# A change to a kernel

A Trainium2 kernel in raw Bass. Each change is traced through the code before it is run; then its result is given, and at the end why.

## The inputs

The reference program's inputs, by name, type and shape:

~~~text
x: float32 [4, 512, 512]
fside_BxSxS_0: float32 [4, 512, 512]
cond_512: float32 [4, 128]
L0_cond_w: float32 [512]
L0_cond_u: float32 [512]
L0_ffn_rms_weight: float32 [512]
L0_ffn_router_w: float32 [512, 8]
L0_ffn_w_gate: float32 [8, 512, 256]
L0_ffn_w_up: float32 [8, 512, 256]
L0_ffn_w_down: float32 [8, 256, 512]
L0_ffn_sw_gate: float32 [512, 256]
L0_ffn_sw_up: float32 [512, 256]
L0_ffn_sw_down: float32 [256, 512]
L1_cond_w: float32 [512]
L1_cond_u: float32 [512]
L1_ffn_gate_w: float32 [32, 512]
L1_ffn_w1: float32 [32, 512, 352]
L1_ffn_w2: float32 [32, 352, 512]
L1_ffn_w3: float32 [32, 512, 352]
L1_ffn_sw1: float32 [512, 704]
L1_ffn_sw2: float32 [704, 512]
L1_ffn_sw3: float32 [512, 704]
~~~

## The kernel

This version passes the check below. Parts that the changes do not touch are left out, as marked.

~~~python
from contextlib import ExitStack
import concourse.bass as bass
from concourse import mybir
P = 128
T = 2048
D = 512
NT = T // P
ROWS = T + 512
CAP = 512
F32 = mybir.dt.float32
F16 = mybir.dt.float16
I32 = mybir.dt.int32
# ... lines 13 to 16 left out
XS = 8.0
WS = 64.0
UN = 1.0 / (XS * WS)
E30 = 10686474581524.463
EXPERTS = (8, 32)
TOPK = (2, 6)
INNER = (256, 352)
NKS = (2, 3)
# ... lines 25 to 30 stand in the diff
    if n < R0:
        return "shared", 0, n
    if n < S1:
        return "routed", 0, n - R0
    if n < R1:
# ... lines 36 to 38 left out
    what, l, j = kind(n)
# ... lines 40 to 42 left out
def xslot(n):
    what, l, j = kind(n)
    if l == 0:
        return n
    return S1 + j // 2 if what == "shared" else 71 + j
# ... lines 48 to 54 stand in the diff
        for c in range(3):
            out.append((0, e, c * 1024, 1024, e * 3072 + c * 1024, "pool" if 3 <= len(out) < 15 or len(out) % 2 else "dve"))
# ... lines 57 to 70 stand in the diff
def gate_step(i):
    return min(i + 5, 15) if i < 12 else 16
def stages():
    done = dict(load=0, hi=0, lo=0)
    def loads(n, upto):
        for _ in range(n):
# ... lines 77 to 80 left out
    def splits(n, low=True):
        for _ in range(n):
# ... lines 83 to 91 left out
    def weights(n, upto):
        for _ in range(n):
            yield from loads(2, upto)
            yield from splits(1)
            yield from loads(2, upto)
# ... lines 97 to 325 left out
        yield from splits(1, low=False)
# ... lines 327 to 465 left out
    for j in range(3):
        yield "gather", R1 + j
    yield from shared(31, "gu")
    yield from shared(29, "down")
# ... lines 470 to 501 stand in the diff
    for n in range(NBLK):
        o, _, last = finished(n)
        if last:
            how = "add" if n >= R1 or n < R0 else "store"
            had[how, o % 4] = had.get((how, o % 4), 0) + 1
            out.append((how, had[how, o % 4]))
    return out
OUT = outputs()
def build(nc, xtok, fT, cst, svec, cond, rout, gatew, W0, W1, Y1):
    with ExitStack() as ctx:
        ctx.enter_context(nc.allow_low_precision(reason="sums of at most 16 ones are exact in float16"))
        def sb(name, shape, dt=F32):
            return ctx.enter_context(nc.sbuf_tensor(name, shape, dt))
        def sem(name):
            return ctx.enter_context(nc.semaphore(name))
        X = [nc.dram_tensor(f"xrows{l}", [ROWS, D + 32 * l], F32, kind="Internal").ap() for l in range(2)]
# ... lines 518 to 522 left out
        psG = [[ctx.enter_context(nc.psum_tensor(f"psG{a}{c}", [P, 512], F32)) for c in range(2)] for a in range(2)]
        psX = ctx.enter_context(nc.psum_tensor("psX", [P, 512], F32))
        psH = ctx.enter_context(nc.psum_tensor("psH", [P, 512], F32))
        psO = [ctx.enter_context(nc.psum_tensor(f"psO{a}", [P, 512], F32)) for a in range(2)]
# ... lines 527 to 541 left out
        Whi = sb("Whi", [P, 9 * 3072], F16)
        Wlo = sb("Wlo", [P, 9 * 3072], F16)
# ... lines 544 to 548 left out
        FD = [sb(f"wkFD{i}", [P, 512]) for i in range(2)]
        FN = [sb(f"wkFN{i}", [P, 512]) for i in range(2)]
        RT = [sb(f"RT{i}", [P, 4, 512]) for i in range(2)]
# ... lines 552 to 558 stand in the diff
        X1 = [K[0], K[1], EU[0], EU[1], EK, EKV]
        PK = [[FD[0], FN[0]], [FD[1], FN[1]]]
        WSL = sb("WSL", [P, 8])
        H32 = [sb(f"H32{i}", [P, 384]) for i in range(2)]
        HSall = sb("HS", [P, 1536], F16)
# ... lines 564 to 574 left out
        OH = sb("OH", [P, 4 * 6 * 32])
# ... lines 576 to 590 left out
        le = sb("le", [P, 39, 8], F16)
        pos1 = le[:, :, :].rearrange("p j e -> p (j e)")[:, 0:256].bitcast(F32)
        wk0 = sb("wk0", [P, NT, 2])
# ... lines 594 to 602 stand in the diff
        d_x = [sem(f"d_x{i}") for i in range(6)]
        d_y = [sem(f"d_y{i}") for i in range(6)]
        d_pick = [sem(f"d_pick{i}") for i in range(2)]
        d_first = sem("d_first")
# ... lines 607 to 612 stand in the diff
        d_base = [sem(f"d_base{i}") for i in range(2)]
        d_back = [sem(f"d_back{i}") for i in range(8)]
        d_store = [sem(f"d_store{i}") for i in range(4)]
        d_add = [sem(f"d_add{i}") for i in range(4)]
        s_zero, s_c16, s_cs0, s_cs1, s_dec, s_one, s_gain, s_exw, s_half, s_rms, s_rw = (sem(n) for n in (
            "s_zero", "s_c16", "s_cs0", "s_cs1", "s_dec", "s_one", "s_gain", "s_exw", "s_half", "s_rms", "s_rw"))
        (k_ekr, k_eu, k_min, k_ekv, k_fd, k_fn, k_gd, k_gn, k_sd, k_sn, k_den, k_euv, k_num, k_rec, k_out,
         k_turned, k_rt) = (sem(n) for n in (
             "k_ekr", "k_eu", "k_min", "k_ekv", "k_fd", "k_fn", "k_gd", "k_gn", "k_sd", "k_sn", "k_den", "k_euv",
             "k_num", "k_rec", "k_out", "k_turned", "k_rt"))
        f_part, f_x1, f_tanh, f_gate, f_sq, f_var, f_pow, f_turned, f_ht, f_hi, f_lo, f_lgm, f_lg = (sem(n) for n in (
            "f_part", "f_x1", "f_tanh", "f_gate", "f_sq", "f_var", "f_pow", "f_turned", "f_ht", "f_hi", "f_lo", "f_lgm", "f_lg"))
        r_sub, r_ex, r_et, r_mask, r_wd, r_red, r_pos, r_posr, r_hot, r_tab, r_idx, r_cnt, r_cni, r_exp, r_wk, r_sl = (
            sem(n) for n in ("r_sub", "r_ex", "r_et", "r_mask", "r_wd", "r_red", "r_pos", "r_posr", "r_hot", "r_tab",
                             "r_idx", "r_cnt", "r_cni", "r_exp", "r_wk", "r_sl"))
        v_link = sem("v_link")
        w_scl, w_hi, w_lov, w_lop = (sem(n) for n in ("w_scl", "w_hi", "w_lov", "w_lop"))
# ... lines 630 to 635 stand in the diff
        def unit(n):
            l, b = BATCHES[n // 4]
            return l, b, n % 4
        def tile(f):
            return divmod(f, NT)
        def low(k):
            who, count = low_count(k)
            return (w_lov if who == "dve" else w_lop), count
        def last_pieces(n):
            what, l, j = kind(n)
            if l == 0:
                ks = range(3) if what == "shared" else range(3, 27)
            else:
                m = j % 2 if what == "shared" else 2 + j // 4
                ks = range(27 + 4 * m, 31 + 4 * m)
            return sorted({PIECES[k][5]: k for k in ks}.values())
        def staged(k):
            l, e, c0, cw, at, who = PIECES[k]
            if k in AHEAD:
                m = AHEAD.index(k)
                to = AHEAD_AT[m // 2]
                return (Whi, Wlo)[m % 2][:, to:to + 2 * cw].bitcast(F32), d_ahead[m], 16
            m = RING.index(k)
            return ST[m % 2][:, 0:cw], d_w[m % 2], 16 * (m // 2 + 1)
# ... lines 660 to 666 left out
        def bank(o):
            return 0 if S1 <= o < 71 else o % 2
# ... lines 669 to 672 left out
        def landed(eng, o):
            how, count = OUT[o]
            eng.wait_ge((d_store if how == "store" else d_add)[o % 4], 16 * count)
        def place_of(z):
            if z < 11:
                return XSp[(z + 2) % 4][:, :, :].rearrange("p x c -> p (x c)")
            if z == 11:
# ... lines 680 to 696 stand in the diff
            else:
                x_there(eng, z)
        def x_free(eng, z):
            if z < S1:
                eng.wait_ge(b_gu, z + 1)
# ... lines 702 to 708 stand in the diff
            return psX if n < KX else psG[0][1]
        def f_bank(f):
            return psG[0][1] if f < 11 or f in (12, 14) else psX
        def f_room(f):
            return OT[:, 0:512] if f in (11, 13, 15) else HT32[:, :]
        def hs(n):
            l = kind(n)[1]
            return HS[l][n % 3 if l == 0 else n % 2]
        def h_bank(n):
            return psX if R0 - 1 <= n < S1 and n % 2 else psH
        def h_free(eng, n):
# ... lines 720 to 725 stand in the diff
            return 4 * i // 16 * 4 + 4 if l == 0 else (24 + i // 4 * 4 + 4 if i < 8 else 32)
        block = ctx.enter_context(nc.Block())
        @block.sync
        def _(eng):
            def setup(_):
                for dst, src in ((C[:, :], cst), (sv[:, :], svec), (cnd[:, :, :], cond),
                                 (rw[0][:, :, :], rout), (rw[1][:, :, :], gatew)):
                    S.dma_start(dst, src).then_inc(d_const, 16)
            def dummies(_):
                eng.wait_ge(s_zero, 1)
                for k in range(4):
                    rows = slice(T + P * k, T + P * k + P)
                    for dst, w in ((X[0], D), (X[1], D + 32), (Y1, D)):
                        S.dma_start(dst[rows, :], zero[:, 0:w]).then_inc(d_zero, 16)
            def first(g):
                S.dma_start(Y0[g * 256:g * 256 + 256, :], xtok[g * 256:g * 256 + 256, :]).then_inc(d_first, 16)
            def k_load(n):
# ... lines 743 to 746 left out
                S.dma_start(K[n % 2][:, :], fT[c * P:c * P + P, b * 512:b * 512 + 512]).then_inc(d_k[n % 2], 16)
            def k_store(bb):
                b = BATCHES[bb][1]
                eng.wait_ge(k_rt, 4 * bb + 4)
                S.dma_start(BASE[(b - 2) * 512:(b - 1) * 512, :].rearrange("(q p) c -> p q c", p=P),
                            RT[b % 2][:, :, :]).then_inc(d_base[b % 2], 16)
            def k_back(i):
                eng.wait_ge(f_gate, NT + i - 8 + 1)
                eng.wait_ge(k_rt, 32)
                S.dma_start(RT[i // 4 % 2][:, i % 4, :], BASE[(i - 8) * P:(i - 7) * P, :]).then_inc(d_back[i - 8], 16)
            def x_load(f):
                if f >= 6:
                    eng.wait_ge(f_turned, f - 5)
                    eng.wait_ge(f_lo, f - 5)
                if f == 4:
                    eng.wait_ge(d_zero, 16 * 12)
                S.dma_start(XR[f % 6], xtok[f * P:f * P + P, :]).then_inc(d_x[f % 6], 16)
            def y_load(i):
# ... lines 765 to 770 left out
                S.dma_start(X1[i % 6][:, :], Y0[i * P:i * P + P, :]).then_inc(d_y[i % 6], 16)
            def row(f):
                l, i = tile(f)
                eng.wait_ge(f_lo, f + 1)
                S.dma_start(X[l][i * P:i * P + P, 0:D],
                            place_of(i if l == 0 else S1 + i).bitcast(F32)).then_inc(d_row[f % 6], 16)
            def x_turn(z):
# ... lines 778 to 791 stand in the diff
                if b < 0:
                    return
                eng.wait_ge(r_wd, b + 1)
                S.dma_start(X[1][b * 512:b * 512 + 512, D:D + 32].rearrange("(q p) e -> p q e", p=P),
                            Wd[b % 2][:, :, :]).then_inc(d_gatew[b % 2], 16)
            def w_load(k):
                l, e, c0, cw, at, who = PIECES[k]
                if k not in AHEAD and k >= 2:
                    eng.wait_ge(*low(RING[RING.index(k) - 2]))
                if k in AHEAD and l == 1:
                    eng.wait_ge(b_down, R0 + {24576: 0, 0: NT, 3072: 2 * NT}[AHEAD_AT[AHEAD.index(k) // 2]])
                at, there, count = staged(k)
                S.dma_start(at, WD[l][e][:, c0:c0 + cw]).then_inc(there, 16)
            def down(n):
                what, l, j = kind(n)
                o, first, last = finished(n)
                if what == "shared" and l == 1 and last:
                    i = j // 2
                    eng.wait_ge(b_outv, shared_of(o))
                    S.dma_start(Y[l][i * P:i * P + P, :], OB[o % 4][:, :]).then_inc(d_store[o % 4], 16)
                if what == "routed" and l == 0:
                    eng.wait_ge(b_outa, routed_of(o))
                    S.dma_start(SL[j * P:j * P + P, :], OB[o % 4][:, :]).then_inc(d_store[o % 4], 16)
            def end(_):
                for k in range(4):
                    eng.wait_ge(d_add[k], 16 * max(c for o, (w, c) in enumerate(OUT) if w == "add" and o % 4 == k))
# ... lines 818 to 825 left out
        def _(eng):
            def k_mul(n):
# ... lines 828 to 830 left out
                G.tensor_tensor(EKV[:, :], EK[:, :], K[n % 2][:, :], ALU.mult).then_inc(k_ekv, 1)
            def k_num_(n):
# ... lines 833 to 836 left out
                G.tensor_tensor(FN[n % 2][:, :], FN[n % 2][:, :], EU[n % 2][:, :], ALU.add).then_inc(k_num, 1)
            def f_var_(f):
# ... lines 839 to 841 left out
                G.tensor_tensor(sm[:, f, 2:3], sm[:, f, 1:2], half[:, :], ALU.pow).then_inc(f_pow, 1)
            def w_lo(k):
# ... lines 844 to 854 stand in the diff
                    for f in range(NT * l + 10, NT * l + 16):
                        eng.wait_ge(d_row[f % 6], 16 * rows_stored(f))
# ... lines 857 to 878 stand in the diff
                if what == "shared" and l == 0:
                    eng.wait_ge(b_out0, n + 1)
                    eng.wait_ge(d_first, 16 * (j // 2 + 1))
                    G.dma_start(Y0[j * P:j * P + P, :], OB[o % 4][:, :], accum_op=ALU.add).then_inc(d_add[o % 4], 16)
                if what == "shared" or l == 0:
                    return
                eng.wait_ge(b_outa, routed_of(o))
# ... lines 886 to 888 left out
                G.indirect_dma_start(
                    out=Y1[:, :], out_offset=bass.IndirectOffsetOnAxis(ap=idx[1][:, j:j + 1], axis=0),
                    in_=OB[o % 4][:, :], in_offset=None, compute_op=ALU.add).then_inc(d_add[o % 4], 16)
            def pick(i):
# ... lines 893 to 899 left out
                for k in range(2):
                    G.indirect_dma_start(
                        out=PK[i % 2][k][:, :], out_offset=None, in_=SL[:, :],
                        in_offset=bass.IndirectOffsetOnAxis(ap=sl0[:, 2 * i + k:2 * i + k + 1], axis=0)
# ... lines 904 to 909 left out
        def _(eng):
# ... lines 911 to 928 left out
            def k_fwd(n):
                l, b, c = unit(n)
                gain = dcg[:, l, c, b:b + 1]
# ... lines 932 to 966 left out
            def f_sq_(f):
# ... lines 968 to 970 left out
                A.activation(squares[:, 0:512], XR[f % 6], ACT.Square, accum_out=sm[:, f, 0:1]).then_inc(f_sq, 1)
            def f_hi_(f):
# ... lines 973 to 985 left out
                A.activation(place_of(z)[:, 0:512], XR[f % 6], ACT.Copy,
                             scale=sm[:, f, 2:3] if l == 0 else XS).then_inc(f_hi, 1)
            def f_turn(f):
                eng.wait_ge(f_turned, f + 1)
                if f >= 1:
                    eng.wait_ge(f_lgm, f - 1 if 11 <= f < NT else f)
                A.copy(f_room(f), f_bank(f)[:, :]).then_inc(f_ht, 1)
            def r_top(g):
# ... lines 994 to 996 left out
                A.activation(ex[:, :, 0:E], ex[:, :, 0:E], ACT.Exp).then_inc(r_ex, 1)
                if l == 0:
                    A.activation(et[:, :, 0:K_], et[:, :, 0:K_], ACT.Exp).then_inc(r_et, 1)
            def w_hi_(k):
                l, e, c0, cw, at, who = PIECES[k]
                st, there, count = staged(k)
                hi = Whi[:, at:at + cw]
                eng.wait_ge(there, count)
# ... lines 1005 to 1011 stand in the diff
                    for j in AHEAD[4:6] + AHEAD[8:]:
                        eng.wait_ge(*low(j))
                if spare(k) is not None:
                    eng.wait_ge(b_down, spare(k) + 1)
# ... lines 1016 to 1022 left out
                else:
                    op = A.activation(st if who == "pool" else hi, st, ACT.Copy, scale=WS)
                if who == "pool":
                    op.then_inc(w_scl, 1)
                    eng.wait_ge(w_scl, low_count(k)[1])
                    A.copy(hi, st).then_inc(w_hi, 1)
                else:
# ... lines 1030 to 1037 stand in the diff
                eng.wait_ge(b_gu, n + 1)
                if n >= 2:
                    eng.wait_ge(b_ht, n - 1)
                A.activation(H32[a][:, 0:F], psG[a][0][:, 0:F], ACT.Tanh, scale=0.5 * UN).then_inc(b_tanh, 1)
            def h_turn(n):
# ... lines 1043 to 1045 left out
                if l == 0:
                    if n >= 3:
                        eng.wait_ge(b_down, n - 2)
                    A.activation(hs(n)[:, 0, 0:w], bank_[:, 0:w], ACT.Copy, scale=-1.0).then_inc(b_hshi, 1)
# ... lines 1050 to 1055 stand in the diff
                A.activation(hs(n)[:, 1, 0:w], h_bank(n)[:, 0:w], ACT.Copy, scale=-1.0).then_inc(b_hslo, 1)
            def down(n):
                what, l, j = kind(n)
# ... lines 1059 to 1061 left out
                eng.wait_ge(b_down, n + 1)
                if o >= 4:
                    landed(eng, o - 4)
                if what == "shared":
                    A.activation(OB[o % 4][:, :], psO[bank(o)][:, :], ACT.Copy, scale=UN).then_inc(b_out0, 1)
                    return
                scale = UN
                if l == 1:
                    eng.wait_ge(b_wsl, j + 1)
                    scale = WSL[:, n % 8:n % 8 + 1]
# ... lines 1072 to 1078 stand in the diff
        @block.vector
        def _(eng):
            links = [0]
            def after(op):
                links[0] += 1
                op.then_inc(v_link, 1)
                eng.wait_ge(v_link, links[0])
            def setup(_):
# ... lines 1087 to 1093 left out
                V.tensor_scalar(rmsw[:, :], sv[:, 16:20], WS, None, ALU.mult).then_inc(s_rms, 1)
# ... lines 1095 to 1097 left out
                V.tensor_reduce(cs[:, 0, 0:4], cnd[:, :, :], AX_X, ALU.add).then_inc(s_cs0, 1)
# ... lines 1099 to 1182 left out
            def f_lo_(f):
                l, i = tile(f)
                z = f if l == 0 else S1 + i
                at = place_of(z)
# ... lines 1187 to 1287 left out
            def split_slot(ks):
# ... lines 1289 to 1291 left out
                after(V.scalar_tensor_tensor(out=qa[:, ks], in0=gj[:, ks], scalar=-128.0, in1=gq[:, ks],
                                             op0=ALU.mult, op1=ALU.add))
            def hots(h):
                A16, B16 = AB[h % 3]
                if h >= 3:
# ... lines 1297 to 1303 stand in the diff
                                bc(qa[:, n0:n0 + 4].unsqueeze(2), [P, 4, P]), ALU.is_equal)
                for r in range(4):
                    i, n = (4 * h + r) // TOPK[1], n0 + r
                    op = V.tensor_scalar(B16[:, r, 0:NB1], iota16[:, 0:NB1], ja[:, n:n + 1], tid[:, i:i + 1],
# ... lines 1308 to 1311 left out
            def rows(l, src, work):
                after(V.scalar_tensor_tensor(out=work, in0=src, scalar=0.0, in1=dconst[:, 0:src.shape[1]],
                                             op0=ALU.is_equal, op1=ALU.mult))
                V.scalar_tensor_tensor(out=idx[l][:, :], in0=src, scalar=-1.0, in1=work, op0=ALU.add,
                                       op1=ALU.add).then_inc(r_idx, 1)
# ... lines 1317 to 1331 left out
            def table0(_):
                psl = l_bank[0]
                eng.wait_ge(r_cnt, 1)
                V.tensor_scalar(cni[:, :], psl[:, 0:8], 127.0, None, ALU.add).then_inc(r_cni, 1)
# ... lines 1336 to 1348 left out
                V.tensor_tensor(B0, bc(iota16[:, 0:NB0].unsqueeze(1), [P, 32, NB0]),
                                bc(ja[:, :].unsqueeze(2), [P, 32, NB0]), ALU.is_equal).then_inc(r_hot, 1)
# ... lines 1351 to 1363 left out
            def w_lo(k):
                l, e, c0, cw, at, who = PIECES[k]
# ... lines 1366 to 1368 left out
                st = staged(k)[0]
                if l == 0 and c0 < 2048:
                    for h in range(2):
                        q, part = c0 // 512 + h, slice(at + h * 512, at + h * 512 + 512)
                        op = V.scalar_tensor_tensor(out=Wlo[:, part], in0=st[:, h * 512:h * 512 + 512],
# ... lines 1374 to 1389 stand in the diff
                g, u = (psG[a][0][:, 0:F], psG[a][0][:, F:2 * F]) if l == 0 else (psG[a][0][:, 0:F], psG[a][1][:, 0:F])
                H = H32[a][:, 0:F]
                eng.wait_ge(b_tanh, n + 1)
                V.scalar_tensor_tensor(out=H, in0=H, scalar=1.0, in1=g, op0=ALU.add, op1=ALU.mult).then_inc(b_sil, 1)
                eng.wait_ge(b_sil, n + 1)
                V.scalar_tensor_tensor(out=H, in0=H, scalar=(-0.5, 0.5)[l] * XS * UN * UN, in1=u, op0=ALU.mult,
                                       op1=ALU.mult).then_inc(b_h, 1)
            def h_turn(n):
# ... lines 1398 to 1401 left out
                V.tensor_tensor(hs(n)[:, 1, 0:w], psH[:, 0:w], hs(n)[:, 0, 0:w], ALU.subtract).then_inc(b_hslo, 1)
            def down(n):
# ... lines 1404 to 1407 left out
                eng.wait_ge(b_down, n + 1)
                landed(eng, o - 4)
                before = X1[j // 2 % 6]
                V.scalar_tensor_tensor(out=OB[o % 4][:, :], in0=psO[bank(o)][:, :], scalar=UN, in1=before[:, :],
                                       op0=ALU.mult, op1=ALU.add).then_inc(b_outv, 1)
# ... lines 1413 to 1419 stand in the diff
        @block.tensor
        def _(eng):
            columns = {}
# ... lines 1423 to 1440 left out
            def f_turn(f):
# ... lines 1442 to 1447 left out
                if f == NT:
                    eng.wait_ge(b_x, 1)
# ... lines 1450 to 1486 left out
            def hot_pe(h):
                if h == 0:
                    eng.wait_ge(b_outa, NB0)
# ... lines 1490 to 1495 left out
            def r_count(_):
                logits_free()
                eng.wait_ge(r_red, 4)
                M.matmul(l_bank[0][:, 0:8], ones16[:, :], macc[4][:, 0:8], start=True, stop=True).then_inc(r_cnt, 1)
            def table0(_):
                logits_free()
                eng.wait_ge(r_hot, 1)
                for n in range(32):
# ... lines 1504 to 1514 stand in the diff
                if count > 1:
                    eng.wait_ge(b_x, count - 1)
                for q in range(8):
                    op = M.transpose(psX[:, :].bitcast(F16)[:, q * P:q * P + P], place_of(z)[:, q * P:q * P + P],
                                     ident16[:, :])
                op.then_inc(b_turned, 1)
# ... lines 1521 to 1527 stand in the diff
                for k in last_pieces(n):
                    eng.wait_ge(*low(k))
                if n == R0:
# ... lines 1531 to 1536 left out
                    def w(half_, off, width):
                        return half_[:, bass.ds(r * 3072 + off, width)]
                else:
                    at = 8 * 3072 if l == 0 else place1(32 + j % 2 if what == "shared" else j // 4)
                    def w(half_, off, width):
                        return half_[:, at + off:at + off + width]
# ... lines 1543 to 1545 left out
                else:
                    outs = [(psG[a][0][:, 0:F], 0, F), (psG[a][1][:, 0:F], F, F)]
                for q in range(4):
                    off = q * 2 * F
                    for x, half_ in ((0, Whi), (0, Wlo), (1, Whi)):
                        first, last = q == 0 and x == 0 and half_ is Whi, q == 3 and x == 1
# ... lines 1552 to 1557 stand in the diff
                h_free(eng, n)
                if n == R0 - 1:
                    eng.wait_ge(f_ht, NT)
# ... lines 1561 to 1568 left out
            def h_low(n):
# ... lines 1570 to 1573 left out
                M.matmul(h_bank(n)[:, 0:w], ident16[:, :], hs(n)[:, 0, 0:w], start=False, stop=True,
                         skip_group_check=True).then_inc(b_sub, 1)
            def down(n):
# ... lines 1577 to 1583 stand in the diff
                        eng.wait_ge(r_idx, 2)
                    elif before >= 0 and (before < R0 or S1 <= before < 71):
                        if before < R0:
                            eng.wait_ge(b_out0, before + 1)
                        else:
# ... lines 1589 to 1605 stand in the diff
def kernel(**inputs):
    import numpy as np
    import concourse.bacc as bacc
    from concourse.bass_utils import run_bass_kernel_spmd
    f = {k: np.asarray(v) for k, v in inputs.items()}
# ... lines 1611 to 1619 left out
    def cols(v):
# ... lines 1621 to 1626 left out
    def pack(gate, up, downw, nk):
        e, _, F = gate.shape
        gu = np.concatenate([gate, up], axis=2).reshape(e, 4, 128, 2 * F).transpose(0, 2, 1, 3).reshape(e, 128, 8 * F)
# ... lines 1630 to 1632 left out
        return np.ascontiguousarray(np.concatenate([gu, dp], axis=2))
    W0 = pack(np.concatenate([f["L0_ffn_w_gate"], f["L0_ffn_sw_gate"][None]]),
              np.concatenate([f["L0_ffn_w_up"], f["L0_ffn_sw_up"][None]]),
              np.concatenate([f["L0_ffn_w_down"], f["L0_ffn_sw_down"][None]]), 2)
    def halves(a):
        return a.reshape(512, 2, 352).transpose(1, 0, 2)
# ... lines 1639 to 1644 stand in the diff
                    ("rout", rout), ("gatew", gatew), ("W0", W0), ("W1", W1)):
        arrays[name] = a
        args.append(nc.dram_tensor(name, list(a.shape), mybir.dt.from_np(a.dtype), kind="ExternalInput").ap())
    out = nc.dram_tensor("out", [ROWS, D], F32, kind="ExternalOutput").ap()
# ... lines 1649 to 1651 left out
~~~

## The check

Each version is built for the chip and then run in the instruction-level simulator with its race detector on. The run must end, and the outputs must be finite and agree with the reference within bounds. A version can fail by a data race, a semaphore race, a deadlock, NaN or inf, wrong values, a read of memory that it has not written, or a refusal by the build. The simulator fills memory that was never written with NaN and refuses most reads of bytes that still belong to an earlier tile. The race detector takes semaphore waits and drains, with what follows from them, as order. Queue order serves between TensorE's matmuls and transposes, except in the row-tile case below; on another engine it does not order a compute instruction's write after an earlier compute instruction's read, whatever the distance. It also counts as data races, when nothing orders them, two engines on one PSUM bank and 32-partition quadrant, reads included; two matmuls from different row tiles of one tiling mode into one bank and quadrant; and two Pool instructions in which different Q7 cores both read or both write the same 16 partitions, the cores being counted from each operand's start partition. A wait on an engine's compute instruction covers its earlier compute instructions. Most reads of SBUF or PSUM bytes last written under another tensor's name are refused, padding included.

## Change 1, to the kernel above

~~~diff
--- before.py
+++ after.py
@@ -25,6 +25,7 @@
 NB0, NB1 = 39, 128
 SLOTS1 = 6
 R0, S1, R1, NBLK = 16, 55, 87, 215
+PAIRS = NB1 // 2
 BATCHES = ((0, 0), (0, 1), (0, 2), (0, 3), (1, 2), (1, 3), (1, 0), (1, 1))
 KX = 16
 def kind(n):
@@ -48,7 +49,16 @@
 def by_pe(z):
     return z == S1 or z >= 71 and (z < 71 + 12 or (z - 71) % 2 == 1)
 def turns(z):
-    return sum(by_pe(y) for y in range(z + 1)), sum(not by_pe(y) for y in range(z % 4, z + 1, 4))
+    return (sum(by_pe(y) for y in range(z + 1)),
+            sum(not by_pe(y) for y in range(z + 1) if ring(y) == ring(z)))
+def ring(z):
+    return z % 4 if z < 71 else (z - 71) % 4
+def ring_before(z):
+    return max(y for y in range(z) if ring(y) == ring(z))
+def place1(e):
+    return e % SLOTS1 * 4608 if e < 32 else 18432 + (e - 32) * 4352
+def spread(u):
+    return u // 1024 * 1152 + u % 1024
 def pieces():
     out = []
     for e in (8, 0, 1, 2, 3, 4, 5, 6, 7):
@@ -57,14 +67,12 @@
     for m, e in enumerate([32, 33] + list(range(32))):
         for c in range(4):
             pool = 2 <= m < SLOTS1
-            out.append((1, e, c * 1088, 1088, (m + 4) % SLOTS1 * 4352 + c * 1088, "pool" if pool else "dve"))
+            out.append((1, e, c * 1088, 1088, place1(e) + c * (1152 if e < 32 else 1088), "pool" if pool else "dve"))
     return out
 PIECES = pieces()
 AHEAD = (17, 18, 19, 20, 27, 28, 29, 30, 33, 34)
 AHEAD_AT = (18432, 21504, 0, 24576, 3072)
 RING = [k for k in range(len(PIECES)) if k not in AHEAD]
-def place1(e):
-    return (e % SLOTS1 if e < 32 else e - 32 + 4) * 4352
 def low_count(k):
     who = PIECES[k][5]
     return who, sum(p[5] == who for p in PIECES[:k + 1])
@@ -470,32 +478,46 @@
     yield from shared(31, "h_turn")
     yield from shared(30, "down")
     yield from shared(31, "down")
-    def turn(n):
-        if n < NBLK:
-            yield ("turn" if by_pe(xslot(n)) else "x_turn"), xslot(n)
-    def ahead(n):
-        if n + 3 < NBLK:
-            yield "gather", n + 3
-        for m in (n + 1, n + 2):
-            if m < NBLK and by_pe(xslot(m)) == (m == n + 1):
-                yield from turn(m)
-        if n + 1 < NBLK:
-            yield "weight", n + 1
-    yield from turn(R1)
-    yield "weight", R1
-    for j in range(NB1 + 2):
-        n = R1 + j
-        yield from ahead(n)
-        if n < NBLK:
-            yield "gu_pe", n
-            yield "gu", n
-        if 0 <= j - 1 < NB1:
-            yield "h_turn", n - 1
-        if 0 <= j - 2 < NB1:
+    def turn(n, pe):
+        if n < NBLK and by_pe(xslot(n)) == pe:
+            yield ("turn" if pe else "x_turn"), xslot(n)
+    def pair_weights(p):
+        if p >= 2:
+            ready = 63 + 4 * ((2 * p - 6) // 4) if p >= 3 else 59
+            yield from weights(2 if p < 6 else 1, min(ready, len(PIECES)))
+    def tile_in(t, what):
+        if 0 <= t < 3 * PAIRS:
+            yield what, t
+    yield "gather", R1 + 3
+    for n in (R1, R1 + 1):
+        yield from turn(n, True)
+        yield "weight", n
+    yield "clear", 0
+    for p in range(PAIRS + 1):
+        n = R1 + 2 * p
+        for m in (n + 4, n + 5):
+            if m < NBLK:
+                yield "gather", m
+        yield from turn(n + 2, False)
+        yield from tile_in(3 * p, "f_gu")
+        yield from tile_in(3 * p - 1, "f_split")
+        yield from pair_weights(p)
+        yield from tile_in(3 * p + 1, "f_gu")
+        if p < PAIRS:
+            yield "f_split", 3 * p
+        yield from turn(n + 2, True)
+        yield from tile_in(3 * p + 2, "f_gu")
+        yield from turn(n + 3, True)
+        if p < PAIRS:
+            yield "f_split", 3 * p + 1
+        if p >= 1:
             yield "down", n - 2
-        if j >= 3:
-            ready = 63 + 4 * ((j - 5) // 4) if j >= 5 else 59
-            yield from weights(2 if j < 12 else 1, min(ready, len(PIECES)))
+        yield from pair_weights(p)
+        if p >= 1:
+            yield "down", n - 1
+        for m in (n + 2, n + 3):
+            if m < NBLK:
+                yield "weight", m
     yield "end", 0
 def outputs():
     had, out = {}, []
@@ -552,7 +574,8 @@
         HT32 = sb("HT32", [P, 512])
         cnd = HT32[:, :].rearrange("p (b k) -> p b k", b=4)
         sm = sb("sm", [P, NT, 4])
-        XSp = [sb(f"XSp{i}", [P, 2, 512], F16) for i in range(4)]
+        XSall = sb("XSp", [P, 4, 2, 512], F16)
+        XSp = [XSall[:, i, :, :] for i in range(4)]
         XG = [sb(f"XG{i}", [P, D + 32]) for i in range(3)]
         zero, squares = XG[0], XG[2]
         XR = [sb(f"XR{i}", [P, 512])[:, :] for i in range(4)] + [XG[i][:, 0:512] for i in range(2)]
@@ -594,9 +617,15 @@
         sl0 = sb("sl0", [P, 2 * NT], U32)
         A0 = RT[0][:, :, :].rearrange("p q c -> p (q c)").bitcast(F16).rearrange("p (n c) -> p n c", n=32)
         B0 = RT[1][:, 0:2, :].rearrange("p q c -> p (q c)").bitcast(F16)[:, 0:32 * NB0].rearrange("p (n j) -> p n j", n=32)
-        AB = [[W[:, at:at + 512].rearrange("p (r n) -> p r n", r=4) for W, at in pair]
-              for pair in (((Whi, 26112), (Whi, 26624)), ((Wlo, 26112), (Wlo, 26624)), ((Whi, 27136), (Wlo, 27136)))]
+        gaps = [Wlo[:, e * 4608:e * 4608 + 4608].rearrange("p (r n) -> p r n", r=4)[:, :, 1024:1152] for e in range(4)]
+        AB = [gaps[0:2], gaps[2:4], [W[:, 27136:27648].rearrange("p (r n) -> p r n", r=4) for W in (Whi, Wlo)]]
         idt = OT[:, 0:128]
+        XG1 = [XG[i][:, :] for i in range(3)] + [OH[:, 0:D + 32]]
+        FH = [RT[0][:, :, :].rearrange("p q c -> p (q c)")[:, i * 768:i * 768 + 768].rearrange("p (t c) -> p t c", t=3)
+              for i in range(2)]
+        FU = [RT[0][:, 3, i * 256:i * 256 + 256] for i in range(2)]
+        FS = [RT[1][:, :, :].rearrange("p q c -> p (q c)").bitcast(F16)[:, i * 1536:i * 1536 + 1536].rearrange(
+            "p (x t c) -> p x t c", x=2, t=3) for i in range(2)]
         idx = [sb("idx0", [P, 39], U32), posb[:, :].bitcast(U32)]
         d_const, d_zero = sem("d_const"), sem("d_zero")
         d_k = [sem(f"d_k{i}") for i in range(2)]
@@ -607,6 +636,7 @@
         d_w = [sem(f"d_w{i}") for i in range(2)]
         d_ahead = [sem(f"d_ahead{i}") for i in range(len(AHEAD))]
         d_g = [sem(f"d_g{i}") for i in range(3)]
+        d_g1 = [sem(f"d_g1{i}") for i in range(4)]
         d_t = [sem(f"d_t{i}") for i in range(4)]
         d_row = [sem(f"d_row{i}") for i in range(6)]
         d_gatew = [sem(f"d_gatew{i}") for i in range(2)]
@@ -630,6 +660,8 @@
         b_turned, b_x, b_wsl, b_gu, b_tanh, b_sil, b_h, b_ht, b_hshi, b_sub, b_hslo, b_down, b_out0, b_outv, b_outa = (sem(n) for n in (
             "b_turned", "b_x", "b_wsl", "b_gu", "b_tanh", "b_sil", "b_h", "b_ht", "b_hshi", "b_sub", "b_hslo",
             "b_down", "b_out0", "b_outv", "b_outa"))
+        b_clear, b_fgu, b_ftanh, b_flow, b_fsil, b_fh, b_fhi, b_flo = (sem(n) for n in (
+            "b_clear", "b_fgu", "b_ftanh", "b_flow", "b_fsil", "b_fh", "b_fhi", "b_flo"))
         V, A, G, S, M = nc.vector, nc.scalar, nc.gpsimd, nc.sync, nc.tensor
         def bc(ap, shape):
             return ap.to_broadcast(shape)
@@ -680,17 +712,24 @@
                 return RT[0][:, 3, :].bitcast(F16)
             if z < NT:
                 return RT[1][:, z - 12, :].bitcast(F16)
-            if S1 <= z < 71:
+            if z < S1:
+                return XG[(z - R0) % 3][:, 0:512].bitcast(F16)
+            if z < 71:
                 return XG[2][:, 0:512].bitcast(F16)
-            return XG[gathered(z) % 3][:, 0:512].bitcast(F16)
-        def gathered(z):
-            return z - R0 if z < S1 else z - 71 + NB0
+            return XG1[(z - 71) % 4][:, 0:512].bitcast(F16)
+        def gathered(eng, z):
+            if z < S1:
+                g = z - R0
+                eng.wait_ge(d_g[g % 3], 16 * (g // 3 + 1))
+            else:
+                j = z - 71
+                eng.wait_ge(d_g1[j % 4], 16 * (j // 4 + 1))
         def x_there(eng, z):
             pe, dma = turns(z)
             if by_pe(z):
                 eng.wait_ge(b_x, pe)
             else:
-                eng.wait_ge(d_t[z % 4], 16 * dma)
+                eng.wait_ge(d_t[ring(z)], 16 * dma)
         def x_read(eng, z):
             if by_pe(z):
                 eng.wait_ge(b_turned, turns(z)[0])
@@ -702,7 +741,7 @@
             elif z < 71:
                 eng.wait_ge(b_gu, S1 + 2 * (z - S1) + 2)
             else:
-                eng.wait_ge(b_gu, R1 + z - 71 + 1)
+                eng.wait_ge(b_fgu, 3 * ((z - 71) // 2) + 3)
         def rows_stored(f):
             return f // 6 + 1
         def k_bank(n):
@@ -720,6 +759,8 @@
             count = n - 1 if R0 - 1 <= n < S1 else n
             if count >= 1:
                 eng.wait_ge(b_hslo, count)
+        def f_psum(t):
+            return (psG[0][0], psG[0][1], psG[1][0], psG[1][1], psH)[t % 5]
         l_bank = [psG[1][1], psX]
         def k_ready(f):
             l, i = tile(f)
@@ -778,14 +819,13 @@
                 if z < NT or S1 <= z < 71:
                     eng.wait_ge(f_lo, z + 1 if z < NT else NT + z - S1 + 1)
                 else:
-                    g = gathered(z)
-                    eng.wait_ge(d_g[g % 3], 16 * (g // 3 + 1))
+                    gathered(eng, z)
                 if z >= 4:
-                    x_free(eng, z - 4)
+                    x_free(eng, ring_before(z))
                 if 2 <= z < 13:
                     eng.wait_ge(d_row[(z - 2) % 6], 16 * rows_stored(z - 2))
                     x_there(eng, z - 2)
-                S.dma_start_transpose(XSp[z % 4][:, :, :].rearrange("p x (q c) -> p (x q) c", q=4),
+                S.dma_start_transpose(XSp[ring(z)][:, :, :].rearrange("p x (q c) -> p (x q) c", q=4),
                                       place_of(z)).then_inc(d_t[z % 4], 16)
             def r_wts(g):
                 b = g - 4
@@ -844,11 +884,14 @@
                 l, e, c0, cw, at, who = PIECES[k]
                 if who == "pool":
                     eng.wait_ge(w_hi, k + 1)
-                    G.tensor_tensor(Wlo[:, at:at + cw], staged(k)[0], Whi[:, at:at + cw],
-                                    ALU.subtract).then_inc(w_lop, 1)
+                    st, w = staged(k)[0], 1024
+                    op = G.tensor_tensor(Wlo[:, at:at + w], st[:, 0:w], Whi[:, at:at + w], ALU.subtract)
+                    if l == 1:
+                        op = G.tensor_tensor(Whi[:, at + 1088:at + 1152], st[:, w:w + 64],
+                                             Whi[:, at + 1024:at + 1088], ALU.subtract)
+                    op.then_inc(w_lop, 1)
             def gather(n):
                 what, l, j = kind(n)
-                g = n - R0 if l == 0 else NB0 + j
                 if j == 0:
                     eng.wait_ge(r_idx, l + 1)
                     eng.wait_ge(d_zero, 16 * 12)
@@ -857,22 +900,27 @@
                     if l == 1:
                         for o in range(2):
                             eng.wait_ge(d_gatew[o], 16 * 2)
-                if g < 3:
-                    eng.wait_ge(f_turned, NT)
-                    eng.wait_ge(f_lo, NT)
-                    eng.wait_ge(f_sq, NT)
-                if NB0 <= g < NB0 + 3:
-                    eng.wait_ge(f_turned, 2 * NT)
-                    eng.wait_ge(f_lo, 2 * NT)
-                    x_there(eng, 70)
-                if g >= 3:
-                    x_read(eng, xslot(n - 3 if n >= R1 + 3 or l == 0 else S1 - 3 + j))
-                if g >= NB0 + 3:
-                    eng.wait_ge(b_wsl, g - NB0 - 2)
-                w = D + 32 * l
+                if l == 0:
+                    if j < 3:
+                        eng.wait_ge(f_turned, NT)
+                        eng.wait_ge(f_lo, NT)
+                        eng.wait_ge(f_sq, NT)
+                    else:
+                        x_read(eng, xslot(n - 3))
+                    to, there = XG[j % 3][:, 0:D], d_g[j % 3]
+                else:
+                    if j < 3:
+                        eng.wait_ge(f_turned, 2 * NT)
+                        eng.wait_ge(f_lo, 2 * NT)
+                        x_there(eng, 70)
+                        x_read(eng, xslot(S1 - 3 + j))
+                    if j >= 4:
+                        x_read(eng, xslot(n - 4))
+                        eng.wait_ge(b_wsl, j - 3)
+                    to, there = XG1[j % 4], d_g1[j % 4]
                 G.indirect_dma_start(
-                    out=XG[g % 3][:, 0:w], out_offset=None, in_=X[l][:, :],
-                    in_offset=bass.IndirectOffsetOnAxis(ap=idx[l][:, j:j + 1], axis=0)).then_inc(d_g[g % 3], 16)
+                    out=to, out_offset=None, in_=X[l][:, :],
+                    in_offset=bass.IndirectOffsetOnAxis(ap=idx[l][:, j:j + 1], axis=0)).then_inc(there, 16)
             def down(n):
                 what, l, j = kind(n)
                 o, first, last = finished(n)
@@ -1005,7 +1053,7 @@
                 if k == 21:
                     for j in AHEAD[2:4]:
                         eng.wait_ge(*low(j))
-                if k == 33:
+                if k == 32:
                     for j in AHEAD[6:8]:
                         eng.wait_ge(*low(j))
                 if k == 35:
@@ -1030,8 +1078,8 @@
                     op.then_inc(w_hi, 1)
             def turn(z):
                 eng.wait_ge(b_turned, turns(z)[0])
-                x_free(eng, z - 4)
-                A.copy(XSp[z % 4][:, :, :].rearrange("p x c -> p (x c)"), psX[:, :].bitcast(F16)).then_inc(b_x, 1)
+                x_free(eng, ring_before(z))
+                A.copy(XSp[ring(z)][:, :, :].rearrange("p x c -> p (x c)"), psX[:, :].bitcast(F16)).then_inc(b_x, 1)
             def gu(n):
                 l, a = kind(n)[1], n % 2
                 F = INNER[l]
@@ -1050,6 +1098,26 @@
                 else:
                     eng.wait_ge(b_down, max(n - 1, S1))
                     A.copy(hs(n)[:, 0, 0:w], bank_[:, 0:w]).then_inc(b_hshi, 1)
+            def f_gu(t):
+                p, c = divmod(t, 3)
+                rows = 96 if c == 2 else P
+                eng.wait_ge(b_fgu, t + 1)
+                if t == 0:
+                    eng.wait_ge(b_clear, 1)
+                if p >= 2:
+                    eng.wait_ge(b_flo, t - 5)
+                if c == 2:
+                    if p >= 2:
+                        eng.wait_ge(b_fh, t - 5)
+                    A.copy(FU[p % 2][0:64, :], f_psum(t)[64:128, 256:512]).then_inc(b_flow, 1)
+                A.activation(FH[p % 2][0:rows, c, :], f_psum(t)[0:rows, 0:256], ACT.Tanh,
+                             scale=0.5 * UN).then_inc(b_ftanh, 1)
+            def f_split(t):
+                p, c = divmod(t, 3)
+                eng.wait_ge(b_fh, t + 1)
+                if p >= 2:
+                    eng.wait_ge(b_down, R1 + 2 * p - 2)
+                A.copy(FS[p % 2][:, 0, c, :], FH[p % 2][:, c, :]).then_inc(b_fhi, 1)
             def h_low(n):
                 w = NKS[0] * P
                 eng.wait_ge(b_sub, n + 1)
@@ -1072,7 +1140,7 @@
                 A.activation(OB[o % 4][:, :], psO[bank(o)][:, :], ACT.Copy, scale=scale).then_inc(b_outa, 1)
             mine = dict(setup=setup, k_exp=k_exp, k_fwd=k_fwd, k_turn=k_turn, f_tanh=f_tanh_, f_sq=f_sq_,
                         f_hi=f_hi_, f_turn=f_turn, r_top=r_top, w_hi=w_hi_, turn=turn, gu=gu, h_turn=h_turn,
-                        h_low=h_low, down=down)
+                        f_gu=f_gu, f_split=f_split, h_low=h_low, down=down)
             for what, n in stages():
                 if what in mine:
                     mine[what](n)
@@ -1297,7 +1365,7 @@
                     eng.wait_ge(r_tab, 1 + h - 2)
                 else:
                     eng.wait_ge(b_down, S1)
-                    for j in AHEAD[6:8]:
+                    for j in AHEAD[4:]:
                         eng.wait_ge(*low(j))
                 n0 = 4 * h % 24
                 V.tensor_tensor(A16, bc(iota16[:, :].unsqueeze(1), [P, 4, P]),
@@ -1374,16 +1442,49 @@
                                                     scalar=rmsw[:, q:q + 1], in1=Whi[:, part], op0=ALU.mult,
                                                     op1=ALU.subtract)
                 else:
-                    op = V.scalar_tensor_tensor(out=Wlo[:, at:at + cw], in0=st, scalar=WS,
-                                                in1=Whi[:, at:at + cw], op0=ALU.mult, op1=ALU.subtract)
+                    w = 1024 if l == 1 and e < 32 else cw
+                    op = V.scalar_tensor_tensor(out=Wlo[:, at:at + w], in0=st[:, 0:w], scalar=WS,
+                                                in1=Whi[:, at:at + w], op0=ALU.mult, op1=ALU.subtract)
+                    if w < cw:
+                        op = V.scalar_tensor_tensor(out=Whi[:, at + 1088:at + 1152], in0=st[:, w:cw], scalar=WS,
+                                                    in1=Whi[:, at + 1024:at + 1088], op0=ALU.mult, op1=ALU.subtract)
                 op.then_inc(w_lov, 1)
             def weight(n):
                 j = n - R1
-                g, e = NB0 + j, j // 4
-                eng.wait_ge(d_g[g % 3], 16 * (g // 3 + 1))
+                e = j // 4
+                gathered(eng, 71 + j)
                 if j >= 8:
-                    eng.wait_ge(b_outa, g - 7)
-                V.tensor_copy(WSL[:, n % 8:n % 8 + 1], XG[g % 3][:, D + e:D + e + 1]).then_inc(b_wsl, 1)
+                    eng.wait_ge(b_outa, NB0 + j - 7)
+                V.tensor_copy(WSL[:, n % 8:n % 8 + 1], XG1[j % 4][:, D + e:D + e + 1]).then_inc(b_wsl, 1)
+            def clear(_):
+                for i in range(2):
+                    op = V.memset(FH[i][:, 2, :], 0.0)
+                op.then_inc(b_clear, 1)
+            def f_gu(t):
+                p, c = divmod(t, 3)
+                rows = 96 if c == 2 else P
+                H, ps, gain = FH[p % 2][:, c, :], f_psum(t), 0.5 * XS * UN * UN
+                eng.wait_ge(b_ftanh, t + 1)
+                V.scalar_tensor_tensor(out=H[0:rows, :], in0=H[0:rows, :], scalar=1.0, in1=ps[0:rows, 0:256],
+                                       op0=ALU.add, op1=ALU.mult).then_inc(b_fsil, 1)
+                if c < 2:
+                    eng.wait_ge(b_fsil, t + 1)
+                    V.scalar_tensor_tensor(out=H, in0=H, scalar=gain, in1=ps[:, 256:512], op0=ALU.mult,
+                                           op1=ALU.mult).then_inc(b_fh, 1)
+                    return
+                U = FU[p % 2][0:64, :]
+                eng.wait_ge(b_flow, p + 1)
+                after(V.tensor_tensor(U, U, ps[0:64, 256:512], ALU.add))
+                eng.wait_ge(b_fsil, t + 1)
+                V.scalar_tensor_tensor(out=H[64:96, :], in0=H[64:96, :], scalar=gain, in1=ps[96:128, 0:256],
+                                       op0=ALU.mult, op1=ALU.mult)
+                V.scalar_tensor_tensor(out=H[0:64, :], in0=H[0:64, :], scalar=gain, in1=U, op0=ALU.mult,
+                                       op1=ALU.mult).then_inc(b_fh, 1)
+            def f_split(t):
+                p, c = divmod(t, 3)
+                eng.wait_ge(b_fhi, t + 1)
+                V.tensor_tensor(FS[p % 2][:, 1, c, :], FH[p % 2][:, c, :], FS[p % 2][:, 0, c, :],
+                                ALU.subtract).then_inc(b_flo, 1)
             def gu(n):
                 l, a = kind(n)[1], n % 2
                 F = INNER[l]
@@ -1413,7 +1514,7 @@
             mine = dict(setup=setup, k_min=k_min_, k_fwd=k_fwd, k_bwd=k_bwd, k_den=k_den_, k_rec=k_rec_,
                         k_out=k_out_, x_sum=x_sum, gate=gate, f_var=f_var_, f_lo=f_lo_, logit=logit, r_top=r_top, r_red=r_red_, r_mask=r_mask_,
                         r_wts=r_wts, r_copy=r_copy, r_slot=r_slot, r_place=r_place, hot=hot, places0=places0, table0=table0, table1=table1, w_lo=w_lo, weight=weight, gu=gu,
-                        h_turn=h_turn, down=down)
+                        clear=clear, f_gu=f_gu, f_split=f_split, h_turn=h_turn, down=down)
             for what, n in stages():
                 if what in mine:
                     mine[what](n)
@@ -1504,11 +1605,11 @@
                     op = M.matmul(l_bank[0][:, 0:NB0], A0[:, n, :], B0[:, n, :], start=(n == 0), stop=(n == 31))
                 op.then_inc(r_tab, 1)
             def turn(z):
-                g, count = gathered(z), turns(z)[0]
+                count = turns(z)[0]
                 if z == S1:
                     eng.wait_ge(f_lo, NT + 1)
                 else:
-                    eng.wait_ge(d_g[g % 3], 16 * (g // 3 + 1))
+                    gathered(eng, z)
                 if z in (S1, 71):
                     logits_free()
                     eng.wait_ge(s_c16, 1)
@@ -1521,7 +1622,7 @@
             def gu_pe(n):
                 what, l, j = kind(n)
                 F, a = INNER[l], n % 2
-                hx = XSp[xslot(n) % 4]
+                hx = XSp[ring(xslot(n))]
                 x_there(eng, xslot(n))
                 if n >= 2:
                     eng.wait_ge(b_h, n - 1)
@@ -1552,6 +1653,40 @@
                         for o, c, nn in outs:
                             op = M.matmul(o, hx[:, x, q * P:q * P + P], w(half_, off + c, nn), start=first, stop=last)
                 op.then_inc(b_gu, 1)
+            def f_gu(t):
+                p, c = divmod(t, 3)
+                n = R1 + 2 * p
+                ps, s, at = f_psum(t), ring(xslot(n)), place1(p // 2)
+                if c == 0:
+                    for h in range(2):
+                        x_there(eng, xslot(n + h))
+                    for k in last_pieces(n):
+                        eng.wait_ge(*low(k))
+                if t == 0:
+                    eng.wait_ge(b_h, R1)
+                if t == 4:
+                    eng.wait_ge(b_hslo, R1)
+                if t >= 5:
+                    eng.wait_ge(b_fh, t - 4)
+                def x(which, q):
+                    return XSall[:, s:s + 2, which, q * P:q * P + P]
+                def sums(cols):
+                    return ps[:, cols:cols + 256].rearrange("p (b c) -> p b c", b=2)
+                for half_, off in ((0, (0, 128, 256)[c]), (1, (384, 512)[c] if c < 2 else None)):
+                    if off is None:
+                        break
+                    for q in range(4):
+                        to = at + spread(q * 640 + off)
+                        for which, W in ((0, Whi), (1, Whi), (0, Wlo)):
+                            op = M.matmul(sums(half_ * 256), W[:, to:to + P], x(which, q),
+                                          start=(q == 0 and which == 0 and W is Whi), stop=(q == 3 and W is Wlo))
+                if c == 2:
+                    for q in range(4):
+                        to = at + q * 1152 + 1024
+                        for which in range(2):
+                            op = M.matmul(sums(256), Whi[:, to:to + P], x(which, q),
+                                          start=(q == 0 and which == 0), stop=(q == 3 and which == 1))
+                op.then_inc(b_fgu, 1)
             def h_turn(n):
                 a, bank_ = n % 2, h_bank(n)
                 eng.wait_ge(b_h, n + 1)
@@ -1577,7 +1712,10 @@
                 what, l, j = kind(n)
                 NK = NKS[l]
                 o, first, last = finished(n)
-                eng.wait_ge(b_hslo, n + 1)
+                if n < R1:
+                    eng.wait_ge(b_hslo, n + 1)
+                else:
+                    eng.wait_ge(b_flo, 3 * (j // 2) + 3)
                 if first:
                     before = o - 1 if S1 < o < 71 or o == S1 else o - 2
                     if o == 71:
@@ -1589,17 +1727,25 @@
                             eng.wait_ge(b_outv, shared_of(before))
                     elif before >= 0:
                         eng.wait_ge(b_outa, routed_of(before))
-                off0 = 8 * INNER[l]
+                off0 = 8 * INNER[l] if n < R1 else 2560
+                def h(x, q):
+                    if n >= R1:
+                        return FS[j // 2 % 2][:, x, q, j % 2 * P:j % 2 * P + P]
+                    return hs(n)[:, x, q * P:q * P + P]
+                def w(half_, off):
+                    if n >= R1:
+                        to = place1(j // 4) + spread(off)
+                        return half_[:, to:to + 512]
+                    return columns[n](half_, off, 512)
                 for q in range(NK):
                     for x, half_ in ((0, Whi), (0, Wlo), (1, Whi)):
-                        op = M.matmul(psO[bank(o)][:, :], hs(n)[:, x, q * P:q * P + P],
-                                      columns[n](half_, off0 + q * 512, 512),
+                        op = M.matmul(psO[bank(o)][:, :], h(x, q), w(half_, off0 + q * 512),
                                       start=(q == 0 and x == 0 and half_ is Whi and first),
                                       stop=(q == NK - 1 and x == 1 and last))
                 op.then_inc(b_down, 1)
             mine = dict(k_turn=k_turn, f_turn=f_turn, logit=logit, r_pos=r_pos_, hot_pe=hot_pe, r_count=r_count,
                         table0=table0,
-                        turn=turn, gu_pe=gu_pe, h_turn=h_turn, h_low=h_low, down=down)
+                        turn=turn, gu_pe=gu_pe, f_gu=f_gu, h_turn=h_turn, h_low=h_low, down=down)
             for what, n in stages():
                 if what in mine:
                     mine[what](n)
@@ -1639,6 +1785,10 @@
     W1 = pack(np.concatenate([f["L1_ffn_w1"], halves(f["L1_ffn_sw1"])]),
               np.concatenate([f["L1_ffn_w3"], halves(f["L1_ffn_sw3"])]),
               np.concatenate([f["L1_ffn_w2"], f["L1_ffn_sw2"].reshape(2, 352, 512)]), 3)
+    order = np.concatenate([np.arange(352), np.arange(672, 704), np.arange(352, 608)])
+    gu = W1[0:32, :, 0:2816].reshape(32, 128, 4, 704)
+    main = np.concatenate([gu[:, :, :, order].reshape(32, 128, 2560), W1[0:32, :, 2816:]], axis=2)
+    W1[0:32] = np.concatenate([main.reshape(32, 128, 4, 1024), gu[:, :, :, 608:672]], axis=3).reshape(32, 128, 4352)
     nc = bacc.Bacc("TRN2", target_bir_lowering=False, num_devices=1)
     arrays, args = {}, []
     for name, a in (("x", x), ("fT", fT), ("cst", cst), ("svec", svec), ("cond", cond),
~~~

### Trace

1. The hunks in the diff's order.
 - Constants and helpers: `PAIRS` = 64. `turns` now counts by `ring(y) == ring(z)`. New `ring`, `ring_before`, `place1` (stride 4608, shared at 18432 and 22784) and `spread`.
 - `pieces`: layer 1 pieces step by 1152 for e < 32.
 - `stages`: the routed layer 1 blocks run in pairs with `f_gu`, `f_split`, `clear`.
 - Buffers: `XSall` is one tensor; `AB` moves to gaps in Wlo; `XG1` adds OH; `FH`/`FU` sit in RT[0] and `FS` in RT[1].
 - Semaphores: d_g1[0..3] and eight b_* names.
 - Helpers: `place_of`, `gathered`, `x_there` (now d_t[ring(z)]), `x_free`, `f_psum`.
 - sync: the `x_turn` waits and its destination slot.
 - gpsimd: `w_lo` split in two, `gather` rewritten.
 - scalar: k == 32 wait, `turn` slot, `f_gu`, `f_split`.
 - vector: `hots` wait, `w_lo`, `weight`, `clear`, `f_gu`, `f_split`.
 - tensor: `turn`, `gu_pe` slot, `f_gu`, `down`.
 - host: W1 reordering.

2. Slots. `ring(z)` is z % 4 below 71 and (z - 71) % 4 from there on. So ring(71)=0 while 71 % 4 = 3, and every z >= 71 has z % 4 = (ring(z) + 3) % 4. A pair starts at even j, so s is 0 or 2, and `XSall[:, s:s + 2, which, ...]` stays inside four slots. That closes the bounds question.

3. Weight placement. Six slots of 4608 fill 27648 = 9*3072 exactly. Expert 33 ends at 22784+4352 = 27136, and the third AB pair takes 27136:27648. A piece in a routed slot spans 1152: Whi holds 1024 main, 64 high and 64 low columns. `w_lo` writes the low part at at+1088..1152, which matches `at + q * 1152 + 1024` with width P in the tensor engine. Does staging at 24576 overlap expert 33's second piece, 23872..24960? It does, and `if k == 32` waits for AHEAD[6:8] first. The body of `spare` is not printed, so slot release for k >= 35 cannot be judged.

4. The host layout. `order` gives 352 + 32 + 256 = 640 columns per q, and 4*640 = 2560, plus 1536 for down = 4096 = 4*1024. `spread(q*640+off)` with off 0, 128, 256, 384, 512 stays on 128 multiples and never crosses a 1024 boundary. The down columns start at 2560, and 2560+512q never crosses one either. Tile c=2, half 0 covers columns 256..383: gate 256..351 in rows 0..95, then up 320..351 in rows 96..127. Half 1 uses the 64 high columns and 64 low columns for up 256..319. The vector engine multiplies rows 64:96 by ps[96:128, 0:256] and rows 0:64 by the sum of high and low. Numerically this is coherent.

5. New elementwise buffers. FH takes 2*768 of RT[0]'s 2048 columns, and FU takes columns 1536..2047, so they are disjoint. FS takes 2*1536 float16, which is 1536 float32 columns of RT[1]. Is FH rows 96..127 at c=2 unwritten? `V.memset(FH[i][:, 2, :], 0.0)` fills it for both i, and the scalar side waits for `b_clear` 1 at t = 0. Later tanh writes only rows 0:96, so the zeros last.

6. PSUM rotation. Five banks, t % 5; `eng.wait_ge(b_fh, t - 4)` at t=5 needs b_fh 1, the last reader of tile 0. t=0 waits b_h R1 and t=4 waits b_hslo R1. Scalar reads the bank before `b_ftanh`, and vector reads after it. The FU copy precedes tanh on scalar, so vector's bank read comes after both. No bank conflict appears here.

7. Reuse of the work buffers at p=2 (t=6). FH needs b_flo 1, which is tile 0. FS needs b_down R1+2, both blocks of pair 0. FU at t=8 needs b_fh 3, tile 2. All three are exact.

8. Gather j=3 writes OH with no wait of its own. It follows gather j=0 on Pool, which waits `r_idx` 2, incremented by vector after the layer 1 positions. The lines that last read OH are left out, so this is not decided.

9. Now the DMA turns. The wait is `eng.wait_ge(d_t[ring(z)], 16 * dma)`, with dma from `turns(z)` counting by ring. The increment in `x_turn` reads `place_of(z)).then_inc(d_t[z % 4], 16)`, a context line left as it was. Do these name the same semaphore? For z < 71 they do. For z >= 71 they differ, by step 2.

10. Which z >= 71 use x_turn? `by_pe` is true for z in 71..82 and whenever z-71 is odd. The DMA ones are 83, 85, 87, and so on: z-71 = 12, 14, 16. Their rings are 0, 2, 0, 2; their z % 4 values are 3, 1, 3, 1.

11. The count for z = 83. Ring 0 members below 71 are 0, 4, ..., 68, 18 of them, none by PE since S1 = 55 is ring 3. Members 71, 75, 79 are PE. Adding 83 gives dma = 19, so the wait is d_t[0] >= 304. Increments of d_t[0] come from x_turn with z % 4 == 0: the 18 below 71 give 288. Above 71 an even z has odd z-71 and is by PE, so it never issues x_turn. d_t[0] stays at 288 for ever. For z = 85 the wait is on d_t[2], likewise fed by no later x_turn.

12. Where it is met. x_turn(83) is issued at p=5 by `turn(n + 2, False)` and increments d_t[3]. At p=6, tensor `f_gu(18)` has c=0 and calls `x_there(eng, xslot(n + h))` with h=0, z=83: d_t[0] >= 304 never holds. The later f_gu, down and b_fgu increments all stand behind it. Scalar, vector, Pool and sync then stop on their own waits for those. No other printed line increments d_t.

13. Could the misplaced increments be a semaphore race instead? x_turn(83) first waits `x_free(eng, ring_before(z))`, z=79, which is b_fgu 3*4+3 = 15. That lies after every shared block whose d_t[3] wait was met, and no later wait names d_t[1] or d_t[3]. No ambiguous meeting is seen.

14. Weighing. The mismatch of d_t index is certain on every schedule and stops the tensor queue at pair 6. The undecided points (`spare`, OH's last reader) rest on unseen lines and show no fault. Pairs 0 to 5 use PE turns only and trace cleanly. The forecast is a hang at z = 83.

Verdict before the run: it deadlocks (chance of passing: 3 in 100).

### Result

The version deadlocked.

~~~text
DeadlockException: Deadlock detected!
simulate(): machine quiescent with 13 timeline(s) still parked — deadlock:
  Core 0: PL is stuck at I-2002 (EventSemaphore, just before kernel.py:921): d_t0 (Sem138) is 288 and must be >= 304. Everything found on this core that adds to it has run; SP I-741 (DmaTransposeAnt, kernel.py:828) is the last in program order.
  Core 0: PE is stuck at I-18551 (EventSemaphore, just before kernel.py:1681): d_t0 (Sem138) is 288 and must be >= 304. Everything found on this core that adds to it has run; SP I-741 (DmaTransposeAnt, kernel.py:828) is the last in program order.
  Core 0: SP is stuck at I-811 (EventSemaphore, just before kernel.py:828): d_g10 (Sem134) is 64 and must be >= 80. PL I-2005 (DMACopy, kernel.py:
~~~

## Trying a fix

Steps 9 to 12 found it: PE waits in `f_gu(18)` for d_t0 at 304, which stays at 288. PL's equal wait is `gather` j=16; SP awaits that gather for z=87, d_g10 64 against 80. The message is cut there. The increment must take `ring(z)`, matching `x_there`.

~~~diff
--- before.py
+++ after.py
@@ -827,5 +827,5 @@
                     x_there(eng, z - 2)
                 S.dma_start_transpose(XSp[ring(z)][:, :, :].rearrange("p x (q c) -> p (x q) c", q=4),
-                                      place_of(z)).then_inc(d_t[z % 4], 16)
+                                      place_of(z)).then_inc(d_t[ring(z)], 16)
             def r_wts(g):
                 b = g - 4
~~~

Slots 83 and 85 now raise d_t[0] and d_t[2] from 288 to 304, the counts awaited; below 71 nothing changes. The transpose of 87 follows gather 16 and the reads of 83, so no early increment mixes with a counted one. Pairs from 6 on run for the first time, and `spare` and the last reader of OH rest on left-out lines. A hidden fault is possible but not indicated. Chance of passing: 89 in 100.

The patched version passed the check.

The pass confirms the forecast: with the increment on `d_t[ring(z)]`, pair 6 and everything behind it ran to the end. The patch cures the fault; it adds no wait and gives up no overlap or part of the change. The printed code shows no other `d_t` increment to mend. The try said that `spare` and the last reader of `OH` rest on left-out lines; the pass does not prove their order, and the patched version was not run on a chip.

## Why change 1 failed

The deciding rule comes from the code: a wait for at least a count can end only if enough increments go to the very semaphore that it names. Before the change, the `turns` count, the wait in `x_there`, the increment in `x_turn` and the slot all used `z % 4`, so they agreed for each tile. A chip would hang too (not run), since the Trainium skill's page on debugging hangs lists unsatisfiable semaphore waits as a cause.

The trace in hindsight. The forecast was right, and steps 9 to 12 decided it. One false statement stands in step 12: "Scalar, vector, Pool and sync then stop on their own waits for those", meaning the tensor increments. Pool is parked on the same `d_t0` count as PE, and SP on `d_g10`, which the gather of j = 16 would supply. Steps 3 and 8 left `spare` and the last reader of `OH` open on left-out lines; the patched version has the same code there and the check raised no objection, but the printed lines still do not show why that code is safe. The run showed no second fault.

To carry over. When a change replaces an index formula for a ring of slots, check that the increment, the wait and the count still agree on one formula, and try the first index at which old and new differ and that really takes that path.
